# A change to a kernel

A Trainium2 kernel in raw Bass. Each change is traced through the code before it is run; then its result is given, and at the end why.

## The inputs

From the reference program:

~~~python
kernel_name = 'mk_seq_preln_d1_jaxref_r4_bfeaa9'
_drawn_inputs = setup_inputs
def setup_inputs(seed: int=0):
    np.random.seed(seed)
    _w = jnp.asarray
    def _L0_attn_setup():
        import jax, jax.numpy as jnp
        import numpy as np
        from jax import lax
        DIM = 256
        B, N = (4, 1024)
        def _rmsnorm(x, gamma):
            scale = jnp.asarray(x.shape[-1], x.dtype) ** 0.5
            norm = jnp.sqrt(jnp.sum(x * x, axis=-1, keepdims=True))
            return x / jnp.maximum(norm, 1e-12) * scale * gamma
        key = jax.random.key(seed)
        k1, k2 = jax.random.split(key)
        x = jax.random.normal(k1, (B, N, DIM), dtype=jnp.float32)
        w_qkva = jax.random.normal(k2, (3 * DIM, DIM), dtype=jnp.float32) * DIM ** (-0.5)
        gamma = jnp.ones((DIM,), dtype=jnp.float32)
        return {'x': x, 'w_qkva': w_qkva, 'gamma': gamma}
    _L0_attn_in = _L0_attn_setup()
    def _L0_ffn_setup():
        import jax, jax.numpy as jnp
        import numpy as np
        D_MODEL = 256
        HIDDEN = 1024
        NUM_ROUTED = 7
        TOP_K = 2
        def _swiglu(x_flat, wg, wu, wd):
            g = jnp.einsum('nd,edh->enh', x_flat, wg)
            u = jnp.einsum('nd,edh->enh', x_flat, wu)
            h = jax.nn.silu(g) * u
            return jnp.einsum('enh,ehd->end', h, wd)
        key = jax.random.key(seed)
        ks = jax.random.split(key, 8)
        s = 0.02
        return {'x': jax.random.normal(ks[0], (4, 512, D_MODEL), jnp.float32), 'router_w': jax.random.normal(ks[1], (NUM_ROUTED, D_MODEL), jnp.float32) * s, 'w_gate': jax.random.normal(ks[2], (NUM_ROUTED, D_MODEL, HIDDEN), jnp.float32) * s, 'w_up': jax.random.normal(ks[3], (NUM_ROUTED, D_MODEL, HIDDEN), jnp.float32) * s, 'w_down': jax.random.normal(ks[4], (NUM_ROUTED, HIDDEN, D_MODEL), jnp.float32) * s, 'sw_gate': jax.random.normal(ks[5], (1, D_MODEL, HIDDEN), jnp.float32) * s, 'sw_up': jax.random.normal(ks[6], (1, D_MODEL, HIDDEN), jnp.float32) * s, 'sw_down': jax.random.normal(ks[7], (1, HIDDEN, D_MODEL), jnp.float32) * s}
    _L0_ffn_in = _L0_ffn_setup()
    _d = {'L0_attn_x': _L0_attn_in['x'], 'L0_attn_w_qkva': _L0_attn_in['w_qkva'], 'L0_attn_gamma': _L0_attn_in['gamma'], 'L0_ffn_router_w': _L0_ffn_in['router_w'], 'L0_ffn_w_gate': _L0_ffn_in['w_gate'], 'L0_ffn_w_up': _L0_ffn_in['w_up'], 'L0_ffn_w_down': _L0_ffn_in['w_down'], 'L0_ffn_sw_gate': _L0_ffn_in['sw_gate'], 'L0_ffn_sw_up': _L0_ffn_in['sw_up'], 'L0_ffn_sw_down': _L0_ffn_in['sw_down']}
    _x0 = _d['L0_attn_x']
    _d['L0_attn_x'] = jax.random.normal(jax.random.fold_in(jax.random.key(seed), 1), (4, 1024, 256), dtype=_x0.dtype)
    del _x0
    return _d
def setup_inputs(seed=0):
    import zlib
    import numpy as np
    out = dict(_drawn_inputs(seed))
    spreads = {'L0_attn_gamma': (1.0, 0.2)}
    factors = {'L0_ffn_router_w': 4.691,
     'L0_ffn_w_gate': 3.991,
     'L0_ffn_w_up': 3.944,
     'L0_ffn_w_down': 3.948,
     'L0_ffn_sw_gate': 2.85,
     'L0_ffn_sw_up': 2.817,
     'L0_ffn_sw_down': 2.818}
    for name, (base, spread) in spreads.items():
        noise = np.random.default_rng([zlib.crc32(name.encode()), seed]).standard_normal(out[name].shape)
        drawn = base * np.exp(spread * noise) if base else spread * noise
        out[name] = jnp.asarray(drawn.astype(out[name].dtype))
    for name, factor in factors.items():
        out[name] = (out[name] * factor).astype(out[name].dtype)
    return out
~~~

## The kernel

This version passes the check below. Parts that the changes do not touch are left out, as marked.

~~~python
from contextlib import ExitStack
import concourse.bass as bass
from concourse import mybir
F32 = mybir.dt.float32
F32R = mybir.dt.float32r
F16 = mybir.dt.float16
I32 = mybir.dt.int32
ALU = mybir.AluOpType
ACT = mybir.ActivationFunctionType
AX_X = mybir.AxisListType.X
P = 128
SLOT = 256
EPS = 1e-5
TINY2 = 1e-24
LOWEST = -3.0e38
def preln_scan_moe_kernel(nc, x, w_qkva, gamma, router_w, w_gate, w_up, w_down,
                          sw_gate, sw_up, sw_down, out):
    B, S, D = x.shape
    E, _, H = w_gate.shape
    N = B * S
    TILES = N // P
    CH = 512
    CT = CH // P
    NC = N // CH
    KD = D // P
    JH = H // P
    EP = 8
    TOP = 2
    ST = SLOT // P
    SHARED = N // SLOT
    SBN = 4
    SA = SHARED - SBN
    BLOCKS = (TOP * N + E * (P - 1)) // P
    NS = E - 1
    ROUTED = (BLOCKS - NS + 1) // 2
# ... lines 36 to 39 left out
    AT_PAIRS, FULL = QUADS * QUAD, ROUTED * SLOT
    THR = N // P
    COLS = NS + ROUTED * ST
    R0 = SA + NS
    LONES = list(range(SA, R0))
# ... lines 45 to 59 stand in the diff
    assert B == 4 and S == 2 * CH and KD == 2 and WPART == JH * D and SBN % 2 == 0 and E < EP
    x_t = x.rearrange("b (k p) d -> p (b k) d", p=P)
    out_t = out.rearrange("b (k p) d -> p (b k) d", p=P)
    z_dram = nc.dram_tensor("z_rows", [N, D], F32).ap()
    sorted_dram = nc.dram_tensor("sorted_rows", [COLS * P, D], F32).ap()
    y_dram = nc.dram_tensor("expert_rows", [TOP * N + COLS * P, D], F32).ap()
    BK = 32
    NBK = P // BK
    LD = 16 * NBK
# ... lines 69 to 71 left out
    def rows_of(dram, slot):
        return dram.rearrange("(s t p) d -> s p t d", p=P, t=ST)[bass.ds(slot, 1)].rearrange(
            "a p t d -> p (a t) d")
    with ExitStack() as ctx:
        base = [(nc.sbuf_base + 31) // 32 * 32]
        def place(name, shape, dtype=F32, at=None):
# ... lines 78 to 80 left out
            if at is None:
# ... lines 82 to 84 left out
        def sb(name, shape, dtype=F32, at=None):
            return place(name, shape, dtype, at)[0]
        resid = sb("resid", [P, TILES, D])
        w_both, w_hi, w_lo, w_at = [], [], [], []
        for b in range(2):
            t, at = place(f"w_both{b}", [P, 2, 3, WPART], F32R)
# ... lines 91 to 93 left out
            w_at.append(at)
        h_hi, h_at = place("h_hi", [P, JH, QUAD], F32R)
        h_lo = sb("h_lo", [P, JH, QUAD], F32R)
        xs_hi, xs_at = place("xs_hi", [P, 2, KD, QUAD], F32R)
        xs_lo, xs_lo_at = place("xs_lo", [P, 2, KD, QUAD], F32R)
        x_rows, rows_at = place("x_rows", [P, 2, SLOT // BK, KD * BK])
        y_rows, y_at = place("y_rows", [P, 2, ST, D])
# ... lines 101 to 109 left out
        w_nat = sb("w_nat", [P, 3 * KD, D], at=h_at)
        wT_32 = sb("wT_32", [P, 3, KD, D], at=h_at + 8 * KD * CH)
        wT_hi = sb("wT_hi", [P, 3, KD, D], F32R, at=rows_at + 8 * ST * D)
        wT_lo = sb("wT_lo", [P, 3, KD, D], F32R, at=rows_at + 8 * ST * D + 12 * KD * D)
        z_in = [sb("z_in", [P, CH // BK, KD * BK], at=xs_lo_at + 4 * KD * QUAD)] * (NC - 2) + [
            sb("z_in_6", [P, CH // BK, KD * BK], at=hT_at + 12 * KD * CH)]
        zT = [sb("zT", [P, KD, CH], at=xs_at + 4 * KD * QUAD)] * (TILES // CT - 3) + [
# ... lines 117 to 120 left out
        at = hT_at + 8 * KD * CH + 2048
# ... lines 122 to 125 left out
        assert NS + TURNS <= 32
# ... lines 127 to 132 left out
        w_spare = [sb("w_spare0", [P, 3, WPART], at=w_at[1]), sb("w_spare1", [P, 3, WPART], at=w_at[1] + 12 * WPART)]
        w_lone = [w_spare[i % 2] for i in range(NS)]
        w_raw = [sb(f"w_raw{b}", [P, 3, WPART], at=w_at[b] + 12 * WPART) for b in range(2)]
        xs_lone = sb("xs_lone", [P, 2, KD, QUAD], at=xs_at)
        h_lone = sb("h_lone", [P, JH, SLOT], at=h_at)
        GROUPS = TOP * TILES // 16
        assert 16 * P <= 2048 and GROUPS * COLS <= 512 and 16 % GT == 0 and TILES % 16 == 0
        hot_lo = sb("hot_lo", [P, 2, GT, P], F16, at=w_at[1])
        hot_val = sb("hot_val", [P, 2, GT, COLS], F16, at=w_at[1] + 8 * GT * P)
        in_groups = sb("in_groups", [P, GROUPS, COLS], at=w_at[1] + 12 * GT * P)
        hot_hi = sb("hot_hi", [P, GT, COLS], at=w_at[1] + 24 * GT * P)
        pos_lo = sb("pos_lo", [P, TOP, TILES], at=w_at[1] + 24 * GT * P + 4 * GT * COLS)
# ... lines 145 to 151 stand in the diff
        count_i = sb("count_i", [P, P + 1], I32, at=w_at[0])
        count_f = sb("count_f", [P, P])
        lane = sb("lane", [P, 1])
        eps = sb("eps", [P, CT])
        power = sb("power", [P, CT])
        r_nat = sb("r_nat", [E, D])
# ... lines 158 to 161 left out
        stats1 = sb("stats1", [P, CT, 6])
        stats2 = sb("stats2", [P, CT, 6])
        mv1 = sb("mv1", [P, TILES, 2])
        mv2 = sb("mv2", [P, TILES, 2])
        var1 = sb("var1", [P, TILES])
# ... lines 167 to 170 left out
        p_var, p_len = (sb(n, [P, CT]) for n in ("p_var", "p_len"))
# ... lines 172 to 176 left out
        assert EP + TURNS <= 40 and GROUPS <= 8
        logits = sb("logits", [P, TILES, EP])
        first = sb("first", [P, TOP, TILES, EP])
# ... lines 180 to 182 left out
        top = sb("top", [P, TOP, TILES])
        col = sb("col", [P, TILES])
        gap = sb("gap", [P, TILES])
        mix_w = sb("mix_w", [P, TOP, TILES])
# ... lines 187 to 194 left out
        ps = ctx.enter_context(nc.psum_tensor("ps", [P, 8, 512], F32))
        def sem(name):
            return ctx.enter_context(nc.semaphore(name))
        x_in = [sem(f"x_in{g}") for g in range(NC)]
        x_half = [sem("x_half0"), sem("x_half1")]
        w_in = [sem(f"w_in{part}") for part in range(3)]
# ... lines 201 to 214 left out
        mv1_taken = sem("mv1_taken")
        mv1_ready, mv2_ready = sem("mv1_ready"), sem("mv2_ready")
# ... lines 217 to 221 left out
        a_psum, kv_psum, q_psum = sem("a_psum"), sem("kv_psum"), sem("q_psum")
# ... lines 223 to 247 left out
        xT_psum = sem("xT_psum")
# ... lines 249 to 255 left out
        hhi_ready = sem("hhi_ready")
        h_ready = sem("h_ready")
        down_psum = sem("down_psum")
        down_free = sem("down_free")
# ... lines 260 to 266 stand in the diff
        outs = sem("outs")
        PARTS = (2, 1, 0)
        PART_BANKS = (0, 1, 6)
        WARM = (14, 4)
        NB0 = R0 + ROUTED
        def slot_of(i):
            return LONES[i] if i < NS else R0 + i - NS
        def lones_before(n):
            return sum(k < n for k in LONES)
        def blocks_of(i):
            return 1 if i < NS else ST
        def col_of(i):
            return i if i < NS else NS + (i - NS) * ST
        def signals(i):
            return 16 * sum(blocks_of(k) for k in range(i % 2, i + 1, 2))
# ... lines 282 to 288 left out
        def raw_rows(gate, up, down):
            return (gate.rearrange("(p k) h -> p k h", p=P), up.rearrange("(p k) h -> p k h", p=P),
                    down.rearrange("(j p) d -> p j d", p=P))
        def parts_of(w):
            return [w[:, 0, :].rearrange("p (k h) -> p k h", k=KD),
                    w[:, 1, :].rearrange("p (k h) -> p k h", k=KD),
                    w[:, 2, :].rearrange("p (j d) -> p j d", j=JH)]
        @block.sync
        def _(sp):
            for half in range(2):
                ts = slice(half * CT // 2, (half + 1) * CT // 2)
                sp.dma_start(resid[:, ts, :], x_t[:, ts, :]).then_inc(x_half[half], 16)
            w_v = w_qkva.rearrange("(e p) d -> p e d", p=P)
            for part in PARTS:
                es = slice(part * KD, (part + 1) * KD)
                sp.dma_start(w_nat[:, es, :], w_v[:, es, :]).then_inc(w_in[part], 16)
# ... lines 305 to 307 left out
            def load_x(n, slot, dram, par):
                sp.wait_ge(xT_psum, n + 1)
# ... lines 310 to 315 left out
            def store_z(g):
                sp.wait_ge(z_ready, g + 1)
                sp.dma_start(z_v[g], z_all[:, g * CT:(g + 1) * CT, :]).then_inc(z_out[g], 16)
            for g in range(NC - 1):
# ... lines 320 to 323 left out
                if g == NC - 2:
                    sp.wait_ge(q_psum, NC)
# ... lines 326 to 353 left out
            def load_sorted(i):
                n = slot_of(i)
                sp.wait_ge(xT_psum, n + 1)
                sp.wait_ge(x_put[i % 2], 16 * (i // 2 + 1))
                for a in range(NBK):
# ... lines 359 to 361 left out
                    else:
                        sp.dma_start(x_rows[a * BK:(a + 1) * BK, n % 2, :, :],
                                     piece_of(sorted_dram, i - NS + NS // ST, SLOT, a)).then_inc(x_ld[n % 2], 16)
# ... lines 365 to 373 left out
            def put_unit(v, par, nth):
                sp.wait_ge(gath[par], nth)
                sp.dma_start(rows_of(sorted_dram, v + NS // ST), x_stage[:, par, :, :]).then_inc(x_put[par], 16)
            def load_unit(v, par, nth):
                sp.wait_ge(x_put[par], nth)
                for a in range(NBK):
                    sp.dma_start(x_rows[a * BK:(a + 1) * BK, par, :, :],
                                 piece_of(sorted_dram, v + NS // ST, SLOT, a)).then_inc(x_ld[par], 16)
# ... lines 382 to 421 left out
            for j in range(PAIRED):
                r, n, u = QUADS + j, R0 + 2 * QUADS + j, j % 2
                load_down(r + 1, 1 - u, n, shared_rows if r + 1 == TURNS else None)
                if r + 2 <= TURNS:
                    load_gate_up(r + 2, u, n + 1, shared_rows if r + 2 == TURNS else None)
                v = n + 4 - R0
                if v < ROUTED:
# ... lines 429 to 466 stand in the diff
            def own(ins):
                made[0] += 1
                ins.then_inc(pool_step, 1)
            def step(ins):
                own(ins)
                pool.wait_ge(pool_step, made[0])
# ... lines 473 to 475 left out
            own(pool.memset(eps[:, :], EPS))
# ... lines 477 to 492 left out
                step(pool.tensor_tensor(out, a, power[:, :], ALU.pow))
            def scales1(g):
                ts = slice(g * CT, (g + 1) * CT)
                pool.wait_ge(mv1_ready, g + 1)
# ... lines 497 to 502 stand in the diff
                                   ).then_inc(scaled1, 1)
                pool.wait_ge(scaled1, g + 1)
            def scales2(g):
                ts = slice(g * CT, (g + 1) * CT)
                pool.wait_ge(mv2_ready, g + 1)
                step(pool.tensor_tensor(p_var[:, :], mv2[:, ts, 1], eps[:, :], ALU.add))
                inv_sqrt(scale2[:, ts], p_var[:, :])
                step(pool.tensor_tensor(p_len[:, :], mv2[:, ts, 0], scale2[:, ts], ALU.mult))
                pool.tensor_scalar(bias2[:, ts], p_len[:, :], -1.0, None, ALU.mult
# ... lines 512 to 539 left out
            def scatter_y(i):
                if i >= 1:
                    pool.wait_ge(y_out[(i - 1) % 2], signals(i - 1))
                    pool.sem_inc(y_free, 1)
                pool.wait_ge(down_free, slot_of(i) + 2)
                for t in range(blocks_of(i)):
                    c = col_of(i) + t
                    pool.indirect_dma_start(
                        y_dram, bass.IndirectOffsetOnAxis(ap=idx_y[:, c:c + 1], axis=0),
                        y_rows[:, i % 2, t, :], None, bounds_check=TOP * N + COLS * P - 1).then_inc(y_out[i % 2], 16)
# ... lines 550 to 565 left out
            def gather_ahead(i):
                pool.wait_ge(xT_psum, slot_of(i) + 1)
# ... lines 568 to 584 left out
        def _(act):
# ... lines 586 to 597 left out
            def prepare(nth, part):
                if nth == 0:
                    act.wait_ge(prep_done, 1)
                act.wait_ge(prep, nth + 2)
# ... lines 602 to 605 left out
                act.wait_ge(wT_scaled, nth + 1)
                act.activation(wT_hi[:, part, :, :], wT_32[:, part, :, :], ACT.Copy).then_inc(wT_rounded, 1)
            def x_hi(n, h):
                act.wait_ge(xT_psum, n + 3)
# ... lines 610 to 617 left out
            def h_hi_part(g):
                act.wait_ge(hT_psum, g + 1)
                if g >= 2:
                    act.wait_ge(q_psum, g - 1)
                bank = 0 if g else 4
# ... lines 623 to 662 left out
            def lone(i, between=()):
# ... lines 664 to 677 left out
                act.activation(y_rows[:, i % 2, 0, :], ps[:, 4, 0:D], ACT.Copy).then_inc(down_free, 1)
            def slot(n, h, r=None, nxt=None, turns=(), early=False, between=()):
# ... lines 680 to 700 left out
                if r is not None:
                    act.wait_ge(down_psum, n + 2)
                    act.wait_ge(y_free, r)
                    act.activation(y_rows[:, h % 2, :, :], ps[:, 4:6, D:2 * D], ACT.Copy).then_inc(y_half, 1)
            def quad(n, h, r=None, nxt=None, turns=((2, 2), (5, 3)), early=False, between=()):
                for j in range(JH):
                    q = n * PAIRS + j
                    par = j % 2
                    act.wait_ge(gu_psum, q + 1)
                    act.activation(silu[:, par, :, :], ps[:, 2 * par, :].rearrange("p (j n) -> p j n", j=2), ACT.Silu
                                   ).then_inc(silu_ready, 1)
                    if nxt is not None and j in (0, 1, 3, 4):
                        round_w(j // 3, nxt[0], nxt[1], j % 3)
                    act.wait_ge(gated, q + 3)
                    if j == 0:
                        act.wait_ge(down_psum, n + 1)
                    act.activation(h_hi[:, j, :].rearrange("p (j n) -> p j n", j=2), h32_of(par, early), ACT.Copy
                                   ).then_inc(hhi_ready, 1)
                    for at, ahead in turns:
                        if at == j:
                            x_hi(n + ahead, (h + ahead) % 4)
                    if j in between:
                        between[j]()
                if nxt is not None:
                    for half in range(2):
                        round_w(2, nxt[0], nxt[1], half)
                if r is not None:
                    act.wait_ge(down_psum, n + 2)
                    act.wait_ge(y_free, r)
                    act.activation(y_rows[:, 0, :, :], ps[:, 4:6, D:2 * D], ACT.Copy).then_inc(y_half, 1)
                    act.wait_ge(down_psum, n + 3)
                    act.wait_ge(y_free, r + 1)
                    act.activation(y_rows[:, 1, :, :], ps[:, 6:8, D:2 * D], ACT.Copy).then_inc(y_half, 1)
            slot(0, 0, early=True, turns=((2, 1),), between={1: lambda: z_rows(NC - 1), 2: zT_copy})
            slot(1, 1, early=True, turns=((1, 1), (3, 2)))
# ... lines 736 to 738 left out
            for n in range(2, SA - 2, 2):
                quad(n, n % 4, early=True)
            quad(SA - 2, (SA - 2) % 4, turns=())
# ... lines 742 to 747 left out
            assert R0 % 4 == 2
            with act.Fori(0, QUADS // 2) as i:
                for u in range(2):
                    quad(i * 4 + (R0 + 2 * u), 2 - 2 * u, r=i * 4 + (NS + 1 + 2 * u),
                         nxt=(1 - u, i * 16 + loads_of(1 - u, u + 1)))
            P0 = R0 + 2 * QUADS
            with act.Fori(0, PAIRED // 4) as i:
                for u in range(4):
# ... lines 756 to 774 stand in the diff
            for _ in range(WARM[0]):
                pe.transpose(ps[:, 3, 0:P], ident[:, :], ident[:, :])
            pe.wait_ge(small_in, 32)
            pe.transpose(ps[:, 7, 0:KD], g_nat[:, :], ident[0:KD, 0:KD])
# ... lines 779 to 783 left out
            def turn_w(part, bank):
                pe.wait_ge(w_in[part], 16)
                for k in range(KD):
                    for e in range(KD):
                        last = pe.transpose(ps[:, bank, k * D + e * P:k * D + (e + 1) * P],
                                            w_nat[:, part * KD + e, k * P:(k + 1) * P], ident[:, :])
                last.then_inc(prep, 1)
            def turn_first():
                for k in range(CT):
# ... lines 793 to 797 left out
            def turn_h(g):
                pe.wait_ge(h_ready1, g)
                pe.wait_ge(hT_split, g)
                if g >= 4:
                    pe.wait_ge(lg_ready, g - 3)
                bank = 0
                for kd in range(KD):
                    for k in range(CT):
                        last = pe.transpose(ps[:, bank + kd, k * P:(k + 1) * P],
                                            z_all[:, g * CT + k, kd * P:(kd + 1) * P], ident[:, :])
                last.then_inc(hT_psum, 1)
            def turn_last_z():
                pe.wait_ge(z_ready, NC)
                pe.wait_ge(gated, 5)
                for kd in range(KD):
                    for k in range(CT):
                        z = z_all[:, (NC - 1) * CT + k, :].rearrange("p (i k) -> p k i", k=KD)
                        last = pe.transpose(ps[:, kd, k * P:(k + 1) * P], z[:, kd], ident[:, :])
                last.then_inc(zT_psum, 1)
            def route(g, bank):
                pe.wait_ge(zT_ready, g + 1)
                if g >= 1:
                    pe.wait_ge(lg_ready, g)
                for k in range(CT):
                    for kd in range(KD):
                        last = pe.matmul(ps[:, bank, k * EP:k * EP + E],
# ... lines 824 to 832 stand in the diff
                    for i, (w, h, kd) in enumerate(terms):
                        if first and e == 0 and i == len(terms) // KD:
                            pe.wait_ge(hT_split, 1)
                        last = pe.matmul(ps[:, bank + e, :], w[:, part, kd, at:at + P], h[:, c, kd, :],
                                         start=i == 0, stop=i == len(terms) - 1)
                last.then_inc(signal, 1)
            def turn_back(g, bank):
# ... lines 840 to 842 left out
                for k in range(CT):
                    for e in range(KD):
                        at = (k % 2) * D + e * P
                        last = pe.transpose(ps[:, bank + k // 2, at:at + P],
# ... lines 847 to 854 left out
            for g in range(NC):
                one = 2 + 2 * (g % 2)
                two = 6 - one
# ... lines 858 to 863 left out
                project(g, 2, one, a_psum, first=g == 0)
                if g >= 1:
                    turn_back(g - 1, 6)
                if g >= 3:
                    route(g - 3, 0)
                if g >= 1:
                    pe.wait_ge(o_ready, g)
# ... lines 871 to 882 stand in the diff
                pe.wait_ge(res_ready, NC - 1)
                route(g, 7)
            def ranks():
                pe.wait_ge(hot, 1)
# ... lines 887 to 898 left out
            def slot(n, h, buf, m=None, between=(), down=None, skip=NS):
                pe.wait_ge(x_split, n - skip + 1)
                if m is not None:
# ... lines 902 to 904 left out
                for p in range(PAIRS):
                    q = n * PAIRS + p
                    pe.wait_ge(gated, q + 1)
                    for j in (2 * p, 2 * p + 1):
                        if j - 1 in between:
                            between[j - 1]()
                        for part in range(2):
                            o = ps[:, 2 * (p % 2) + j % 2, part * SLOT:(part + 1) * SLOT]
# ... lines 913 to 915 left out
                            for i, (w, xx, kd) in enumerate(terms):
                                last = pe.matmul(o, w[:, part, at[kd]:at[kd] + P], unit(xx, h)[:, kd, :],
# ... lines 918 to 942 left out
            def quad(n, h, buf, m=None, between=(), skip=NS, ahead=2, wide=True):
                pe.wait_ge(x_split, n - skip + 2)
                if m is not None:
                    for k in range(2):
                        pe.wait_ge(wlo_ready[k], m + 1)
                both, hi, lo = w_both[buf], w_hi[buf], w_lo[buf]
                for j in range(JH):
                    pe.wait_ge(gated, n * PAIRS + (j + 1))
                    if j in between:
                        between[j]()
                    for part in range(2):
                        terms = [(w, xx, kd) for kd in range(KD)
                                 for w, xx in ((hi, xs_hi), (hi, xs_lo), (lo, xs_hi))]
                        for i, (w, xx, kd) in enumerate(terms):
                            last = pe.matmul(ps[:, 2 * (j % 2) + part, :],
                                             w[:, part, kd * H + j * P:kd * H + (j + 1) * P],
                                             xx[:, h // 2, kd, :], start=i == 0, stop=i == len(terms) - 1)
                    last.then_inc(gu_psum, 1)
                if m is not None:
                    pe.wait_ge(wlo_ready[2], m + 1)
                pe.wait_ge(down_free, n + 1)
                for j in range(JH):
                    pe.wait_ge(h_ready, (n - skip) * PAIRS + (j + 3))
                    last = down_wide(j, both, hi)
                last.then_inc(down_psum, 1)
                if JH in between:
                    between[JH]()
                if ahead:
                    pe.wait_ge(x_split, n - skip + 4)
                for t in range(ST, 2 * ST):
                    for j in range(JH):
                        if wide:
                            last = down_wide(j, both, hi, (t,))
                            continue
                        terms = ((h_hi, hi), (h_hi, lo), (h_lo, hi))
                        for i, (a, w) in enumerate(terms):
                            last = pe.matmul(ps[:, 6, (t - ST) * D:(t - ST + 1) * D], a[:, j, t * P:(t + 1) * P],
                                             w[:, 2, j * D:(j + 1) * D], start=j == 0 and i == 0,
                                             stop=j == JH - 1 and i == len(terms) - 1)
                last.then_inc(down_psum, 1)
            def lone(i):
# ... lines 984 to 986 left out
                pe.wait_ge(xT_psum, n + 3)
# ... lines 988 to 1009 left out
            slot(0, 0, 0, between={0: last_back, 2: lambda: last_routes(NC - 3),
                                   6: lambda: last_routes(NC - 2), JH - 1: turn_last_z},
                 down=lambda: last_routes(NC - 1), skip=0)
# ... lines 1013 to 1026 left out
            quad(NB0, NB0 % 4, 0, m=TURNS + 1, wide=False)
            quad(NB0 + 2, (NB0 + 2) % 4, 0, ahead=0, wide=False)
        @block.vector
        def _(dve):
            for s, n in ((xT_psum, 2), (gated, 2), (h_ready, 2), (down_psum, 1), (down_free, 1),
                         (y_free, 2)):
                dve.sem_inc(s, n)
            made = [0]
            def step(ins):
                made[0] += 1
                ins.then_inc(dve_step, 1)
                dve.wait_ge(dve_step, made[0])
# ... lines 1039 to 1041 left out
            def collect(g, stats, signal):
                if g >= 1:
                    dve.wait_ge(signal, g)
                for k in range(CT):
                    if signal is mv1_taken and g == 0 and k % 2 == 0:
                        dve.wait_ge(x_half[k // 2], 16)
                    last = dve.bn_stats(stats[:, k, :], resid[:, g * CT + k, :])
                step(last)
            def settle(g, stats, mv, signal):
                for k in range(CT):
                    last = dve.bn_aggr(mv[:, g * CT + k, :], stats[:, k, :])
                last.then_inc(signal, 1)
                dve.wait_ge(signal, g + 1)
            def statistics(g, stats, mv, signal):
                collect(g, stats, signal)
                settle(g, stats, mv, signal)
            def collect1(g):
                if g >= 1:
# ... lines 1060 to 1065 stand in the diff
                dve.tensor_tensor(var1[:, ts], var1[:, ts], mv1[:, ts, 1], ALU.max
                                  ).then_inc(mv1_ready, 1)
            def statistics1(g):
                collect1(g)
                settle1(g)
            def first_rows():
                dve.wait_ge(scaled1, 1)
                for t in range(CT):
                    dve.tensor_scalar(z_all[:, t, :], resid[:, t, :], mv1[:, t, 0:1], scale1[:, t:t + 1],
                                      ALU.subtract, ALU.mult).then_inc(h_first, 1)
            def first_lo(kd, rounded, signal):
                dve.wait_ge(rounded, 1)
                dve.tensor_tensor(hT_lo[:, 0, kd, :], ps[:, 4 + kd, :], hT_hi[:, 0, kd, :].bitcast(F32),
                                  ALU.subtract).then_inc(signal, 1)
            def h_lo_part(g):
                dve.wait_ge(hT_rounded, g + 1)
                bank = 0 if g else 4
                dve.tensor_tensor(hT_lo[:, g % 2, :, :], ps[:, bank:bank + 2, :],
                                  hT_hi[:, g % 2, :, :].bitcast(F32), ALU.subtract
                                  ).then_inc(hT_split, 1)
            def residual(g, bank=6, stats=True):
                dve.wait_ge(o_psum, g + 1)
                rows = resid[:, g * CT:(g + 1) * CT, :]
                back = ps[:, bank:bank + 2, :].rearrange("p b (k d) -> p (b k) d", d=D)
                dve.tensor_tensor(rows, back, rows, ALU.add).then_inc(res_ready, 1)
# ... lines 1091 to 1123 left out
            def times_q(g):
                c, q = g % 2, 2 + 2 * (g % 2)
                dve.wait_ge(q_psum, g + 1)
                dve.tensor_tensor(y_sb[:, c, :, :], ps[:, q:q + 2, :], y_sb[:, c, :, :], ALU.mult
                                  ).then_inc(o_ready, 1)
            def turn_x(h, nth):
                dve.wait_ge(x_ld[h % 2], nth)
                for k in range(KD):
                    half = ps[:, 6, k * SLOT:(k + 1) * SLOT]
                    last = dve.transpose(half.rearrange("p (b j) -> p b j", j=BK),
                                         x_rows[:, h % 2, :, :].rearrange("p b (i k) -> p k b i", k=KD)[:, k])
                last.then_inc(xT_psum, 1)
            def turn_lone(h, nth):
                dve.wait_ge(x_ld[h % 2], nth)
# ... lines 1138 to 1140 left out
                last.then_inc(xT_psum, 1)
            def x_lo(nth, h):
                dve.wait_ge(xhi_ready, nth)
                dve.tensor_tensor(unit(xs_lo, h), ps[:, 6, :].rearrange("p (k n) -> p k n", k=KD),
                                  unit(xs_hi, h).bitcast(F32), ALU.subtract).then_inc(x_split, 1)
            def prepare_lo(nth, part):
                dve.wait_ge(wT_rounded, nth + 1)
                dve.tensor_tensor(wT_lo[:, part, :, :], wT_32[:, part, :, :],
                                  wT_hi[:, part, :, :].bitcast(F32), ALU.subtract).then_inc(wT_split, 1)
            def prepare(nth, part):
                dve.wait_ge(prep, nth + 2)
# ... lines 1152 to 1154 left out
                dve.tensor_copy(wT_hi[:, part, :, :], wT_32[:, part, :, :]).then_inc(wT_rounded, 1)
# ... lines 1156 to 1334 left out
            def hot_rows(c):
                k, t0 = c // (TILES // GT), c % (TILES // GT) * GT
# ... lines 1337 to 1342 left out
                step(dve.tensor_tensor(hot_lo[:, c % 2, :, :], counts(P), wide(pos_lo[:, k, t0:t0 + GT], P),
                                       ALU.is_equal))
            def hot_cols(c):
                k, t0 = c // (TILES // GT), c % (TILES // GT) * GT
                step(dve.tensor_tensor(hot_hi[:, :, :], counts(COLS), wide(pos_hi[:, k, t0:t0 + GT], COLS),
# ... lines 1348 to 1351 left out
                dve.sem_inc(hot_made, 1)
# ... lines 1353 to 1366 left out
            def take_targets():
                dve.wait_ge(listed, 1)
                step(dve.tensor_scalar(rows_f[:, 1, :], count_f[:, 0:COLS], float(P), float(TOP * N + 1),
                                       ALU.mult, ALU.add))
                step(dve.tensor_tensor(rows_f[:, 1, :], rows_f[:, 1, :], lane[:, 0:1].broadcast_to([P, COLS]),
                                       ALU.add))
                step(dve.scalar_tensor_tensor(out=rows_f[:, 1, :], in0=rows_f[:, 0, :], scalar=0.0,
                                              in1=rows_f[:, 1, :], op0=ALU.is_lt, op1=ALU.mult))
# ... lines 1375 to 1392 stand in the diff
                dve.wait_ge(whi_ready[1], m + 1)
                for half in range(2):
                    split_half(m, buf, half)
            def split_half(m, buf, half):
                cols = slice(half * WPART // 2, (half + 1) * WPART // 2)
                if half == 0:
# ... lines 1399 to 1401 left out
                if half:
# ... lines 1403 to 1406 left out
            def add_wide(n, tile):
                rows = resid[:, tile:tile + ST, :]
                dve.wait_ge(down_psum, n + 2)
                if tile >= T0:
                    dve.wait_ge(mixed, mixes[0])
                added[0] += 1
                dve.tensor_tensor(rows, ps[:, 4:6, 0:D], rows, ALU.add).then_inc(half_added, 1)
                dve.wait_ge(half_added, added[0])
                dve.tensor_tensor(rows, ps[:, 4:6, D:2 * D], rows, ALU.add).then_inc(down_free, 1)
                dve.wait_ge(down_free, n + 2)
            def add_narrow(n, tile):
                rows = resid[:, tile:tile + ST, :]
                dve.wait_ge(down_psum, n + 2)
                if tile >= T0:
                    dve.wait_ge(mixed, mixes[0])
                dve.tensor_tensor(rows, ps[:, 6, :].rearrange("p (t d) -> p t d", d=D), rows, ALU.add
# ... lines 1423 to 1466 left out
            def quad(n, h, turns=(), kind="pair", nxt=None, routed=None, shared=None, early=False, between=(), skip=NS):
                for j in range(JH):
                    par = j % 2
                    gate(n, j, par, early, skip, ps[:, 2 * par + 1, :].rearrange("p (j n) -> p j n", j=2))
                    rest(n, j, par, early, skip, h_lo[:, j, :].rearrange("p (j n) -> p j n", j=2),
                         h_hi[:, j, :].rearrange("p (j n) -> p j n", j=2))
                    if j in between:
                        between[j]()
                    for at, ahead, nth in turns:
                        if j == at + 1 and kind == "pair":
                            x_lo(n + ahead - skip + 1, (h + ahead) % 4)
                    for at, ahead, nth in turns:
                        if j == at:
                            turn(n, h, ahead, nth, skip, kind)
                    if nxt is not None and j == JH - 1:
                        split_up(*nxt)
                if "down" in between:
                    between["down"]()
                if shared is not None:
                    add_wide(n, shared * ST)
                if "half" in between:
                    between["half"]()
                if shared is not None:
                    add_narrow(n + 1, shared * ST + ST)
                if routed is not None:
                    for half in range(2):
                        dve.wait_ge(y_half, routed + half)
                        dve.tensor_tensor(y_rows[:, half, :, :], ps[:, 4 + 2 * half:6 + 2 * half, 0:D],
                                          y_rows[:, half, :, :], ALU.add).then_inc(down_free, 1)
                    dve.wait_ge(down_free, n + 3)
# ... lines 1497 to 1535 left out
            slot(0, 0, turns=((1, 1, loads(1)),), shared=0, early=True, skip=0, between={
                ("gated", 0): lambda: statistics2(NC - 1), 1: logits_and_z,
                2: lambda: take_logits(NC - 2, 7), "down": choices})
            slot(1, 1, turns=((0, 1, loads(2)), (2, 2, loads(3))), shared=1, early=True, skip=0, between={
                0: rank_totals, 1: rank_blocks, 2: rank_quarters, "down": kinds_and_places})
            def ahead_of(n):
                return ((1, 2, loads(n + 2)), (4, 3, loads(n + 3)))
            betweens = {
                2: {0: pair_targets, 3: lone_places, 6: lone_targets, 7: find_pairs, "down": move_all,
                    "half": lambda: first_places(0)},
                4: {0: lambda: hot_rows(0), 3: lambda: hot_cols(0), 6: lambda: hot_rows(1), 7: lambda: hot_cols(1),
                    "down": lambda: (first_places(1), lists(2)), "half": lambda: lists(3)},
                6: {0: lambda: hot_rows(4), 3: lambda: hot_cols(4), 6: lambda: hot_rows(5), 7: lambda: hot_cols(5),
                    "down": lambda: lists(6), "half": lambda: lists(7)},
                8: {3: sum_lists, 6: take_lists, 7: take_targets, "down": owners}, 10: {}}
            for n in range(2, SA, 2):
                quad(n, n % 4, turns=ahead_of(n), kind="pair" if n + 2 < SA else "lone", shared=n,
# ... lines 1553 to 1558 left out
            with dve.Fori(0, QUADS // 2) as i:
                for u in range(2):
                    nth = i * (2 * LD) + loads(R0 + 2 * u + 2)
                    quad(i * 4 + (R0 + 2 * u), 2 - 2 * u, turns=((1, 2, nth), (4, 3, nth)),
                         nxt=(i * 2 + (u + 2), 1 - u), routed=i * 4 + (2 * u + 1))
            P0 = R0 + 2 * QUADS
            with dve.Fori(0, PAIRED // 4) as i:
                for u in range(4):
# ... lines 1567 to 1595 stand in the diff
    import numpy as _np
    import concourse.bacc as _bacc
    from concourse import mybir as _mybir
    from concourse.bass_utils import run_bass_kernel_spmd as _run
    nc = _bacc.Bacc("TRN2", target_bir_lowering=False, num_devices=1)
# ... lines 1601 to 1610 left out
~~~

## The check

Each version is built for the chip and then run in the instruction-level simulator with its race detector on. The run must end, and the outputs must be finite and agree with the reference within bounds. A version can fail by a data race, a semaphore race, a deadlock, NaN or inf, wrong values, a read of memory that it has not written, or a refusal by the build. The simulator fills memory that was never written with NaN and refuses most reads of bytes that still belong to an earlier tile. The race detector takes semaphore waits and drains, with what follows from them, as order. Queue order serves between TensorE's matmuls and transposes, except in the row-tile case below; on another engine it does not order a compute instruction's write after an earlier compute instruction's read, whatever the distance. It also counts as data races, when nothing orders them, two engines on one PSUM bank and 32-partition quadrant, reads included; two matmuls from different row tiles of one tiling mode into one bank and quadrant; and two Pool instructions in which different Q7 cores both read or both write the same 16 partitions, the cores being counted from each operand's start partition. A wait on an engine's compute instruction covers its earlier compute instructions. Most reads of SBUF or PSUM bytes last written under another tensor's name are refused, padding included.

## Change 1, to the kernel above

~~~diff
--- before.py
+++ after.py
@@ -45,15 +45,12 @@
     assert SA == 12 and R0 % 2 == 0 and NS % 2 == 0 and TURNS % 2 == 0
     assert PAIRED == 8 and E <= PAIRED and COLS >= BLOCKS
     GT = 8
-    OTHERS = [8, 8, 8, 0]
-    FROM = [sum(OTHERS[:j]) for j in range(SBN + 1)]
-    GOT = ST + max(OTHERS)
     T0 = SA * ST
-    assert FROM[SBN] == T0
-    WEIGHED = 4
-    MIXED = [TOP * (ST + WEIGHED) + WEIGHED, TOP * (2 * ST + WEIGHED) + WEIGHED]
-    MIXED += [MIXED[1] + OTHERS[1], MIXED[1] + OTHERS[1] + OTHERS[2]]
-    assert OTHERS == 3 * [2 * WEIGHED] + [0]
+    BATCH = 4
+    BATCHES = T0 // BATCH
+    OWN = TOP * ST
+    MIXED = [2 * OWN + BATCH * (b + 1) for b in range(5)] + [4 * OWN + BATCH * 6]
+    assert BATCHES == 6 and SBN == 4
     CHUNKS = TOP * TILES // GT
     PAIRS = JH // 2
     WPART = KD * H
@@ -145,7 +142,9 @@
         pos_hi = sb("pos_hi", [P, TOP, TILES], at=w_at[1] + 24 * GT * P + 4 * GT * COLS + 4 * TOP * TILES)
         rows_f = sb("rows_f", [P, 2, COLS], at=w_at[1] + 24 * GT * P + 4 * GT * COLS + 8 * TOP * TILES)
         assert 24 * GT * P + 4 * GT * COLS + 8 * TOP * TILES + 8 * COLS <= 4 * TILES * D and COLS <= P
-        got = sb("got", [P, 2, GOT, TOP, D], at=w_at[1])
+        got = sb("got", [P, T0, TOP, D], at=w_at[1])
+        own_got = [sb("own_got0", [P, ST, TOP, D], at=rows_at), sb("own_got1", [P, ST, TOP, D], at=y_at)]
+        assert 4 * T0 * TOP * D <= 24 * WPART
         ident = sb("ident", [P, P])
         below = sb("below", [P, P])
         ones = sb("ones", [P, P])
@@ -260,7 +259,8 @@
         half_added = sem("half_added")
         y_half = sem("y_half")
         y_out = [sem("y_out0"), sem("y_out1")]
-        got_in = [sem("got_in0"), sem("got_in1")]
+        got_in = [sem(f"got_in{b}") for b in range(BATCHES)]
+        own_in = [sem(f"own_in{j}") for j in range(SBN)]
         weighed = sem("weighed")
         summed = sem("summed")
         mixed = sem("mixed")
@@ -429,38 +429,45 @@
                     put_and_load(v, u, v // 2)
                 else:
                     load_x(n + 4, SA + v - ROUTED, z_dram, u)
-            def store_others(j):
-                sp.dma_start(out_t[:, FROM[j]:FROM[j + 1], :], resid[:, FROM[j]:FROM[j + 1], :]).then_inc(outs, 16)
+            def store_tiles(t0, t1):
+                sp.dma_start(out_t[:, t0:t1, :], resid[:, t0:t1, :]).then_inc(outs, 16)
             def store_own(j):
                 sp.wait_ge(down_free, j + (NB0 + 2))
-                t0 = j * ST + T0
-                sp.dma_start(out_t[:, t0:t0 + ST, :], resid[:, t0:t0 + ST, :]).then_inc(outs, 16)
+                store_tiles(T0 + j * ST, T0 + (j + 1) * ST)
             y_of = y_dram[0:TOP * N].rearrange("(k t p) d -> p k t d", k=TOP, p=P)
-            def load_got(j):
-                u = j % 2
+            def load_got(b):
+                ts = slice(b * BATCH, (b + 1) * BATCH)
                 for k in range(TOP):
-                    sp.dma_start(got[:, u, 0:ST, k, :], y_of[:, k, T0 + j * ST:T0 + (j + 1) * ST, :]
-                                 ).then_inc(got_in[u], 16)
-                    if OTHERS[j]:
-                        sp.dma_start(got[:, u, ST:ST + OTHERS[j], k, :], y_of[:, k, FROM[j]:FROM[j + 1], :]
-                                     ).then_inc(got_in[u], 16)
+                    sp.dma_start(got[:, ts, k, :], y_of[:, k, ts, :]).then_inc(got_in[b], 16)
+            def load_own(j):
+                for k in range(TOP):
+                    sp.dma_start(own_got[j % 2][:, :, k, :], y_of[:, k, T0 + j * ST:T0 + (j + 1) * ST, :]
+                                 ).then_inc(own_in[j], 16)
             for u in range(2):
                 sp.wait_ge(y_out[u], signals(NS + ROUTED - 2 + u))
-            for u in range(2):
-                load_got(u)
-            sp.wait_ge(mixed, MIXED[0])
-            store_others(0)
-            load_got(2)
-            store_own(0)
+            load_got(0)
+            sp.wait_ge(xT_psum, NB0 + SBN + 2)
+            load_own(0)
+            load_got(1)
+            load_own(1)
+            for b in range(2, BATCHES):
+                load_got(b)
+            for j in range(2, SBN):
+                sp.wait_ge(mixed, TOP * ST * (j - 1))
+                load_own(j)
             sp.wait_ge(mixed, MIXED[1])
-            load_got(3)
-            store_own(1)
-            for j in (1, 2):
-                sp.wait_ge(mixed, MIXED[j + 1])
-                store_others(j)
-            for j in (2, 3):
+            store_tiles(0, 2 * BATCH)
+            for j in range(2):
                 store_own(j)
-            sp.wait_ge(outs, 16 * (2 * SBN - 1))
+            sp.wait_ge(mixed, MIXED[3])
+            store_tiles(2 * BATCH, 4 * BATCH)
+            sp.wait_ge(mixed, MIXED[4])
+            store_tiles(4 * BATCH, 5 * BATCH)
+            store_own(2)
+            sp.wait_ge(mixed, MIXED[5])
+            store_tiles(5 * BATCH, 6 * BATCH)
+            store_own(3)
+            sp.wait_ge(outs, 16 * 8)
         @block.gpsimd
         def _(pool):
             made = [0]
@@ -497,6 +504,9 @@
                 if g == 0:
                     pool.tensor_tensor(scale1[:, ts], var1[:, ts], power[:, :], ALU.pow).then_inc(scaled1, 1)
                     return
+                if g >= 2:
+                    step(pool.tensor_scalar(var1[:, ts], mv1[:, ts, 1], EPS, TINY2 / D, ALU.add, ALU.mult))
+                    step(pool.tensor_tensor(var1[:, ts], var1[:, ts], mv1[:, ts, 1], ALU.max))
                 inv_sqrt(scale1[:, ts], var1[:, ts])
                 step(pool.tensor_tensor(p_len[:, :], mv1[:, ts, 0], scale1[:, ts], ALU.mult))
                 pool.tensor_scalar(bias1[:, ts], p_len[:, :], -1.0, None, ALU.mult
@@ -756,19 +766,16 @@
                     slot(i * 4 + (P0 + u), (P0 + u) % 4, r=i * 4 + (P0 + u - R0 + NS + 1), turns=((2, 2),),
                          nxt=(1 - u % 2, i * 32 + loads_of(1 - u % 2, QUADS + u + 1)))
             act.wait_ge(mix_ready, TOP)
-            def weigh(j, ps_):
-                act.wait_ge(got_in[j % 2], (64, 64, 128, 96)[j])
-                for p in ps_:
-                    t = FROM[j] + p - ST
+            def weigh(tiles):
+                for t in tiles:
+                    act.wait_ge(got_in[t // BATCH], 16 * TOP)
                     for k in range(TOP):
-                        act.activation(got[:, j % 2, p, k, :], got[:, j % 2, p, k, :], ACT.Identity,
+                        act.activation(got[:, t, k, :], got[:, t, k, :], ACT.Identity,
                                        scale=mix_w[:, k, t:t + 1]).then_inc(weighed, 1)
-            half = ST + WEIGHED
-            quad(NB0, NB0 % 4, between={6: lambda: weigh(0, range(half, half + 2)),
-                                        7: lambda: weigh(0, range(half + 2, half + WEIGHED))})
-            weigh(1, range(ST, ST + OTHERS[1]))
-            quad(NB0 + 2, (NB0 + 2) % 4, turns=(), between={
-                j: lambda j=j: weigh(2, (ST + j,)) for j in range(OTHERS[2])})
+            quad(NB0, NB0 % 4, between={j: lambda j=j: weigh((j - 4,)) for j in range(4, JH)})
+            weigh(range(4, 12))
+            quad(NB0 + 2, (NB0 + 2) % 4, turns=(), between={j: lambda j=j: weigh((12 + j,)) for j in range(JH)})
+            weigh(range(20, T0))
         @block.tensor
         def _(pe):
             pe.wait_ge(consts, 5)
@@ -824,9 +831,11 @@
                                          zT[g][:, kd, k * P:(k + 1) * P], rT[:, kd, 0:E],
                                          start=kd == 0, stop=kd == KD - 1)
                 last.then_inc(lg_psum, 1)
-            def project(g, part, bank, signal, first=False):
+            def project(g, part, bank, signal, first=False, between=None):
                 c = g % 2
                 for e in range(KD):
+                    if e and between is not None:
+                        between()
                     at = e * P
                     terms = [(w, h, kd) for kd in range(KD)
                              for w, h in ((wT_hi, hT_hi), (wT_hi, hT_lo), (wT_lo, hT_hi))]
@@ -871,12 +880,12 @@
                 if g == 0:
                     pe.wait_ge(wT_split, 2)
                 project(g, 1, two, kv_psum)
-                if g + 1 < NC:
+                if 1 <= g < NC - 1:
                     turn_h(g + 1)
                 pe.wait_ge(a_ready, g + 1)
                 if g == 0:
                     pe.wait_ge(wT_split, 3)
-                project(g, 0, one, q_psum)
+                project(g, 0, one, q_psum, between=(lambda: turn_h(1)) if g == 0 else None)
             def last_back():
                 turn_back(NC - 1, 4)
             def last_routes(g):
@@ -1060,6 +1069,12 @@
                     dve.wait_ge(x_in[g], 16)
                 collect(g, stats1, mv1_taken)
             def settle1(g):
+                if g >= 2:
+                    for k in range(CT):
+                        last = dve.bn_aggr(mv1[:, g * CT + k, :], stats1[:, k, :])
+                    last.then_inc(mv1_ready, 1)
+                    dve.sem_inc(mv1_taken, 1)
+                    return
                 settle(g, stats1, mv1, mv1_taken)
                 ts = slice(g * CT, (g + 1) * CT)
                 step(dve.tensor_scalar(var1[:, ts], mv1[:, ts, 1], EPS, TINY2 / D, ALU.add, ALU.mult))
@@ -1375,18 +1390,17 @@
                 step(dve.tensor_tensor(rows_f[:, 0, :], rows_f[:, 0, :], rows_f[:, 1, :], ALU.add))
                 dve.tensor_copy(idx_y[:, :], rows_f[:, 0, :]).then_inc(listed, 1)
             mixes = [0]
-            def mix(j, ps_):
-                u = j % 2
-                dve.wait_ge(got_in[u], (64, 64, 128, 96)[j])
+            def mix_own(j, ps_):
+                dve.wait_ge(own_in[j], 16 * TOP)
                 first_of = mixes[0]
                 for k in range(TOP):
                     for i, p in enumerate(ps_):
                         if k:
                             dve.wait_ge(mixed, first_of + i + 1)
-                        t = T0 + j * ST + p if p < ST else FROM[j] + p - ST
+                        t = T0 + j * ST + p
                         row = resid[:, t:t + 1, :]
                         mixes[0] += 1
-                        dve.scalar_tensor_tensor(out=row, in0=got[:, u, p, k:k + 1, :],
+                        dve.scalar_tensor_tensor(out=row, in0=own_got[j % 2][:, p, k:k + 1, :],
                                                  scalar=mix_w[:, k, t:t + 1], in1=row,
                                                  op0=ALU.mult, op1=ALU.add).then_inc(mixed, 1)
             def split_up(m, buf):
@@ -1567,29 +1581,26 @@
                     slot(i * 4 + (P0 + u), (P0 + u) % 4, turns=((1, 2, i * (2 * LD) + loads(P0 + u + 2)),),
                          nxt=(i * 4 + (QUADS + u + 2), 1 - u % 2), routed=i * 4 + (2 * QUADS + u + 1))
             dve.wait_ge(mix_ready, TOP)
-            def rows_of_weighed(j, p0):
-                t = FROM[j] + p0 - ST
-                return resid[:, t:t + WEIGHED, :], got[:, j % 2, p0:p0 + WEIGHED, 0, :], got[:, j % 2, p0:p0 + WEIGHED, 1, :]
-            def sum_weighed(j, p0, nth):
-                rows, a, b = rows_of_weighed(j, p0)
-                dve.wait_ge(weighed, TOP * WEIGHED * nth)
-                dve.tensor_tensor(a, a, b, ALU.add).then_inc(summed, 1)
-            def add_weighed(j, p0, nth):
-                rows, a, b = rows_of_weighed(j, p0)
-                dve.wait_ge(summed, nth)
-                mixes[0] += WEIGHED
-                dve.tensor_tensor(rows, rows, a, ALU.add).then_inc(mixed, WEIGHED)
-            half = ST + WEIGHED
+            def sum_weighed(b):
+                ts = slice(b * BATCH, (b + 1) * BATCH)
+                dve.wait_ge(weighed, TOP * BATCH * (b + 1))
+                dve.tensor_tensor(got[:, ts, 0, :], got[:, ts, 0, :], got[:, ts, 1, :], ALU.add).then_inc(summed, 1)
+            def add_weighed(b):
+                ts = slice(b * BATCH, (b + 1) * BATCH)
+                dve.wait_ge(summed, b + 1)
+                mixes[0] += BATCH
+                dve.tensor_tensor(resid[:, ts, :], resid[:, ts, :], got[:, ts, 0, :], ALU.add).then_inc(mixed, BATCH)
+            def mix_weighed(b):
+                sum_weighed(b)
+                add_weighed(b)
             quad(NB0, NB0 % 4, turns=ahead_of(NB0), shared=SA, between={
-                6: lambda: mix(0, (0,)), 7: lambda: mix(0, (1,)),
-                "down": lambda: (mix(0, range(ST, half)), sum_weighed(0, half, 1), add_weighed(0, half, 1)),
-                "half": lambda: mix(1, (0, 1))})
+                6: lambda: mix_own(0, (0,)), 7: lambda: mix_own(0, (1,)),
+                "down": lambda: (mix_own(1, (0, 1)), mix_weighed(0)), "half": lambda: mix_weighed(1)})
             quad(NB0 + 2, (NB0 + 2) % 4, shared=SA + 2, between={
-                0: lambda: sum_weighed(1, ST, 2), 1: lambda: add_weighed(1, ST, 2),
-                2: lambda: sum_weighed(1, half, 3), 3: lambda: add_weighed(1, half, 3),
-                5: lambda: sum_weighed(2, ST, 4), 6: lambda: add_weighed(2, ST, 4),
-                "down": lambda: (sum_weighed(2, half, 5), add_weighed(2, half, 5), mix(2, (0, 1))),
-                "half": lambda: mix(3, (0, 1))})
+                0: lambda: sum_weighed(2), 1: lambda: add_weighed(2),
+                3: lambda: sum_weighed(3), 4: lambda: add_weighed(3),
+                6: lambda: sum_weighed(4), 7: lambda: add_weighed(4),
+                "down": lambda: (mix_own(2, (0, 1)), mix_own(3, (0, 1))), "half": lambda: mix_weighed(5)})
 _INS = ['L0_attn_x', 'L0_attn_w_qkva', 'L0_attn_gamma', 'L0_ffn_router_w', 'L0_ffn_w_gate',
         'L0_ffn_w_up', 'L0_ffn_w_down', 'L0_ffn_sw_gate', 'L0_ffn_sw_up', 'L0_ffn_sw_down']
 def kernel(**inputs):
~~~

### Trace

1. The hunks, in order.
 - Constants: `OTHERS`, `FROM` and `GOT` go. `BATCH = 4`, `BATCHES`, `OWN` and a new `MIXED` come.
 - `got` becomes `[P, T0, TOP, D]` at `w_at[1]`. `own_got` is laid over `x_rows` and `y_rows`.
 - Semaphores: six `got_in`, four `own_in`.
 - SP tail: new loads, waits and stores, with `outs` to 128.
 - Pool `scales1`: `var1` is computed there for g >= 2.
 - ACT tail: `weigh(tiles)` is spread over two quads.
 - PE: `project` gains `between`, and `turn_h(1)` moves inside the q projection of g = 0.
 - DVE `settle1`: for g >= 2 it only aggregates, then `sem_inc(mv1_taken)`.
 - DVE `mix_own`, and the tail with `sum_weighed`, `add_weighed`, `mix_weighed`.

2. Constants. N = 4096, TILES = 32, SA = 12, T0 = 24, BATCHES = 6, NS = 6. BLOCKS = 9081 // 128 = 70, ROUTED = 65 // 2 = 32. R0 = 18, NB0 = 50, PAIRED = 8, so QUADS = 12. OWN = 4. MIXED = 12, 16, 20, 24, 28, 40.
 DVE increments of `mixed`: own 0 gives 4, own 1 gives 8, batch 0 gives 12, batch 1 gives 16, batches 2 to 4 give 20, 24, 28, own 2 and own 3 give 36, batch 5 gives 40. The list agrees.

3. Is there room for the new tensors? `got` takes 4*24*2*256 = 49152 bytes, and `w_both[1]` is 4*2*3*2048 = 49152. `own_got0` takes 4096 bytes, and `x_rows` is 2*8*64*4 = 4096. `own_got1` takes 4096, equal to `y_rows`. No growth.

4. Can `load_got` overwrite weights in use? The last routed slot, n = 49, has u = 3 and buffer 1. SP first waits `y_out[u]` for `signals(NS + ROUTED - 2 + u)`, so the last scatters of both parities have landed. These follow `down_free`, which follows the down matmuls of slot 49. The final quads use buffer 0 (`quad(NB0, NB0 % 4, 0, ...)`). The same wait frees `y_rows` for `own_got1`, and `r=None` keeps ACT from writing it. Closed by the `y_out` waits.

5. Can `load_own(0)` overwrite `x_rows` in use? `xT_psum` starts at 2, and the turn of slot n brings it to n + 3. Slot 53 gives 56, and `sp.wait_ge(xT_psum, NB0 + SBN + 2)` is 56. DVE turns slot 53 at j = 4 of `quad(NB0)`, before `mix_own(0, (0,))` at j = 6. ACT's weigh at j = 4 needs only `got_in[0]`, whose DMAs are issued before the SP wait. `load_own(2)` waits for mixed 4 and `load_own(3)` for mixed 8, after the respective readers. Closed.

6. Stores. Tiles 0-8, 8-16, 16-20, 20-24 and four own pairs make 8 DMAs and cover 32 tiles. `outs` reaches 128. The `down_free` waits are 52 to 55. Closed by `sp.wait_ge(outs, 16 * 8)`.

7. Handshake between ACT and DVE in `quad(NB0)`. ACT weighs tiles 0-3 at j = 4..7, so `weighed` reaches 8. DVE asks for 8 at "down", after all eight gates. At "half" it asks for 16. ACT by then runs `weigh(range(4, 12))`, which needs batches 1 and 2, already issued by SP without a further wait. After it `weighed` is 24. No cycle here.

8. Handshake in `quad(NB0 + 2)`, n = 52. ACT: `between={j: lambda j=j: weigh((12 + j,)) for j in range(JH)}`, two increments per tile. After ACT's j the count is 24 + 2*(j + 1): j = 0 gives 26, j = 3 gives 32, j = 6 gives 38, j = 7 gives 40.
 DVE waits `TOP * BATCH * (b + 1)`: batch 2 at j = 0 needs 24, met. Batch 3 at j = 3 needs 32. Batch 4 at j = 6 needs 40.
 For j = 3: ACT reaches its weigh after `act.wait_ge(gated, q + 3)`, and DVE has issued gate 3 and rest 3 before its own `between[3]`. ACT's j = 3 needs nothing later from DVE, so 32 arrives.
 For j = 6: 40 needs tile 19, which ACT weighs only at j = 7. Does ACT's j = 7 need anything that DVE gives after its j = 6?

9. In ACT's `quad` the order within one j is the `gu_psum` wait, the Silu, `act.wait_ge(gated, q + 3)`, the `h_hi` activation, then `between[j]()`. At j = 7, q = 52*4 + 7 = 215, so it asks for `gated` >= 218.
 The body of DVE's `gate` is left out, but the count follows from printed waits. `gated` starts at 2, and PE asks for `n * PAIRS + (j + 1)` before refilling the bank pair last used at j - 2. Thus one increment per j leaves 4n + j + 3 after gate j. After gate 6 it is 217, and 218 needs gate 7.
 DVE's loop is `gate(n, j, ...)`, `rest(n, j, ...)`, `between[j]()`. Gate 7 stands behind the j = 6 entry `lambda: sum_weighed(4)`, whose first instruction is `dve.wait_ge(weighed, 40)`.
 ACT therefore stops at j = 7 with `weighed` = 38 waiting for gate 7, while DVE stops at j = 6 waiting for 40. No other engine increments `weighed`: the only printed increment is in `weigh`, and it is a newly rewritten function. Could gate 7 escape the cycle? DVE's instruction stream is in order, so it cannot pass the wait. The cycle is closed on every schedule.

10. `settle1` for g >= 2. `last.then_inc(mv1_ready, 1)` covers the four `bn_aggr`, but `dve.sem_inc(mv1_taken, 1)` follows with no wait. The Trainium skill (PSUM page) says an increment on a sequencer-only instruction does not signal completion of earlier engine work. `collect(g + 1)` waits only for `mv1_taken` before `bn_stats` rewrites `stats1`, which `bn_aggr` reads. Whether another DVE wait stands between them, such as the `step` in `statistics2`, is in the omitted lines 1156 to 1334. This stays a possible data race, unproved.

11. Pool's new lines compute `var1` with the same two formulas, each under `step`, after `mv1_ready` g + 1. The operands are SBUF, and the results go to `var1[:, ts]` before `inv_sqrt`. Closed by `step`.

12. `turn_h(1)` now runs after `pe.wait_ge(a_ready, 1)` and between the two halves of the q projection. It writes banks 0 and 1; the projection at g = 0 writes banks 2 and 3, so no accumulation group is disturbed. Whether ACT or DVE waits for this transpose before producing `a_ready` is in omitted lines, and no finding is taken from it.

13. Weighing. Step 9 gives a circular wait fixed by program order on DVE and ACT: batch 4's sum sits one j before its last tile can be weighed. It is met on every schedule. The possible `stats1` race of step 10 would come earlier but depends on unseen lines. The forecast is a deadlock in the last quad, with the race as the lesser possibility.

Verdict before the run: it deadlocks (chance of passing: 3 in 100).

### Result

The version was refused by the build.

~~~text
AssertionError: tensor_tensor on nc.gpsimd: max with in0 dt.float32, in1 dt.float32 and out dt.float32 has no Pool-engine datapath: with a floating-point out the Pool engine runs only pow, or add, subtract and mult on floating-point inputs (neuron-cc: NCC_IBIR766 "the Pool engine only supports pow/add/subtract/mult for float TensorTensor", or NCC_IXCG966 / NCC_IXCG083 when in0 is a 32- or 64-bit integer); use nc.vector.tensor_tensor
  line 1619, in kernel: preln_scan_moe_kernel(nc, *args)
  line 471, in preln_scan_moe_kernel: @block.gpsimd
  line 530, in _: scales1(g)
  line 509, in scales1: step(pool.tensor_tensor(var1[:, ts], var1[:, ts], mv1[:, ts, 1], ALU.max))
~~~

## Trying a fix

The message refuses the floating-point `max` in `scales1`, its line 509: Pool runs only pow, add, subtract and mult there. The change's new `g >= 2` branch moved that instruction from DVE, and step 11 checked only its ordering. `var1` needs a floor of (variance + EPS) * TINY2 / D. Adding that floor keeps the work on Pool; against ordinary variances the term vanishes in fp32, and at zero it equals the maximum. Two later faults are mended too. Step 9 holds: `sum_weighed(4)` at j = 6 needs 40 while ACT stands at 38 behind gate 7, so it moves to j = 7, with its addition at "down". Step 10's `sem_inc` completes nothing, so `collect1` must wait for `mv1_ready`; whether an omitted line already orders this is unknown, but a race is possible.

~~~diff
--- before.py
+++ after.py
@@ -507,5 +507,5 @@
                 if g >= 2:
                     step(pool.tensor_scalar(var1[:, ts], mv1[:, ts, 1], EPS, TINY2 / D, ALU.add, ALU.mult))
-                    step(pool.tensor_tensor(var1[:, ts], var1[:, ts], mv1[:, ts, 1], ALU.max))
+                    step(pool.tensor_tensor(var1[:, ts], var1[:, ts], mv1[:, ts, 1], ALU.add))
                 inv_sqrt(scale1[:, ts], var1[:, ts])
                 step(pool.tensor_tensor(p_len[:, :], mv1[:, ts, 0], scale1[:, ts], ALU.mult))
@@ -1068,4 +1068,6 @@
                 if g >= 1:
                     dve.wait_ge(x_in[g], 16)
+                if g >= 3:
+                    dve.wait_ge(mv1_ready, g)
                 collect(g, stats1, mv1_taken)
             def settle1(g):
@@ -1600,6 +1602,7 @@
                 0: lambda: sum_weighed(2), 1: lambda: add_weighed(2),
                 3: lambda: sum_weighed(3), 4: lambda: add_weighed(3),
-                6: lambda: sum_weighed(4), 7: lambda: add_weighed(4),
-                "down": lambda: (mix_own(2, (0, 1)), mix_own(3, (0, 1))), "half": lambda: mix_weighed(5)})
+                7: lambda: sum_weighed(4),
+                "down": lambda: (add_weighed(4), mix_own(2, (0, 1)), mix_own(3, (0, 1))),
+                "half": lambda: mix_weighed(5)})
 _INS = ['L0_attn_x', 'L0_attn_w_qkva', 'L0_attn_gamma', 'L0_ffn_router_w', 'L0_ffn_w_gate',
         'L0_ffn_w_up', 'L0_ffn_w_down', 'L0_ffn_sw_gate', 'L0_ffn_sw_up', 'L0_ffn_sw_down']
~~~

Pool now gets a permitted add. At j = 7 DVE has issued gate 7 before it waits for 40, so ACT can weigh tile 19. The order of `mixed` increments stays 28, 36, 40, and `MIXED` needs no change. The wait on `mv1_ready` counts only earlier DVE work. The remaining risk lies in omitted lines: the moved `turn_h(1)` may stand in a cycle with `a_ready`, or a hidden wait may rest on the old completion order. Chance of passing: 72 in 100.

The patched version passed the check.

The run confirms that the build accepts Pool's float `add` and that the patched version passes; it was not run on a chip. The patch cures the refusal and keeps `var1` on Pool, but gives up the exact maximum for g >= 2: near a variance of 4e-32 the sum is up to twice it. No run tested the `mv1_ready` wait or the `sum_weighed(4)` move alone. That wait rests on left-out lines, so "must wait" is unproven and it may be extra order. "checked only its ordering" is false: step 11 also named SBUF.

## Why change 1 failed

The case turns on a rule about the engine and the operation, and it comes from the build's message: Pool's float `tensor_tensor` has a short list of operations, and a maximum is not on it. No wait or address matters. Before the change the same formula stood in DVE's `settle1` for every g, as `dve.tensor_tensor(..., ALU.max)`, which is what protected it.

On a chip. The build refuses this version, so no program exists and nothing reaches a chip.

The trace in hindsight. Step 11 went wrong. It had the very line in hand and closed it with "The operands are SBUF" and "Closed by `step`": memory and order were checked, but not whether Pool has the operation. The change's lines use `ALU.max` on `pool`, while the other printed Pool `tensor_tensor` calls use pow, mult and add; that contrast asked for an opcode check against the engine's rules.

The cycle of steps 8 and 9 recounts correctly. It was never run, because the build stopped first; ranking it as the first failure was the error. The patched version does not have it, since batch 4 is summed after gate 7.

Step 10's possible race over `stats1` was not run either. The patched version keeps the early return and the bare `sem_inc`, but from g = 3 `collect1` also waits for `mv1_ready`, whose increment the last `bn_aggr` carries from g = 2 on. Its pass does not show that the race was real.

To carry over. When a change moves an elementwise instruction from the Vector engine to Pool, check its ALU operation and dtypes against what Pool's `tensor_tensor` accepts before checking order; by this message a float32 `max` is refused at build, ahead of any deadlock.
